# Reworked diagonal scratch buffer, and clamp and epsilon steps moved from GPSIMD to the Vector engine, in a hand-synchronised graph-attention kernel

A Trainium2 kernel in raw Bass, reviewed for correctness before it was run.

## The reference

~~~python
import numpy as np
import jax
import jax.numpy as jnp
def _softmax(x, axis=-1):
    return jax.nn.softmax(x, axis=axis)
def _gelu(x):
    return jax.nn.gelu(x, approximate=True)
def _silu(x):
    return jax.nn.silu(x)
def _sigmoid(x):
    return jax.nn.sigmoid(x)
def _layernorm(x, axis=-1, eps=1e-05):
    m = jnp.mean(x, axis=axis, keepdims=True)
    v = jnp.var(x, axis=axis, keepdims=True)
    return (x - m) / jnp.sqrt(v + eps)
def _scatter_add(tgt, idx, src, axis=0):
    return tgt.at[idx].add(src)
def _segment_sum(src, seg, n):
    return jax.ops.segment_sum(src, seg, n)
kernel_name = 'mk_adj_resnorm_d1_adj_r2_7bb461'
def setup_inputs(seed: int=0):
    np.random.seed(seed)
    _w = jnp.asarray
    def _rec_inputs():
        import jax
        import jax.numpy as jnp
        _gk = jax.random.key(seed)
        x = 7.22e-05 + 1 * jax.random.normal(jax.random.fold_in(_gk, 1), (16, 512, 512), jnp.float32)
        _w = (1.0 + jnp.arange(512, dtype=jnp.float32)) ** (-0.5)
        _w = _w / _w.mean()
        _pij = jnp.clip(0.0078125 * _w[:, None] * _w[None, :], 0.0, 1.0)
        _a = jax.random.uniform(jax.random.fold_in(_gk, 2), (512, 512)) < _pij
        _a = jnp.logical_or(_a, jnp.eye(512, dtype=bool))
        _af = _a.astype(jnp.float32)
        adj = _af
        return (x, adj)
    x, adj = _rec_inputs()
    def _L0_gnn_setup():
        import jax, jax.numpy as jnp
        import numpy as np
        EPS = 1e-08
        def _row_stochastic_causal(A, causal_mask):
            A = A * causal_mask
            deg = jnp.maximum(A.sum(axis=-1, keepdims=True), EPS)
            return A / deg
        key = jax.random.key(seed)
        k = jax.random.split(key, 5)
        B, N, D = (4, 1024, 512)
        s = 1.0 / np.sqrt(D)
        h = jax.random.normal(k[0], (B, N, D), dtype=jnp.float32)
        W_lang = jax.random.normal(k[1], (D, D), dtype=jnp.float32) * s
        W_grav = jax.random.normal(k[2], (D, D), dtype=jnp.float32) * s
        W_V = jax.random.normal(k[3], (D, D), dtype=jnp.float32) * s
        W_O = jax.random.normal(k[4], (D, D), dtype=jnp.float32) * s
        causal_mask = jnp.tril(jnp.ones((N, N), dtype=jnp.float32))
        gate_logit = jnp.zeros((), jnp.float32)
        log_sigma = jnp.zeros((), jnp.float32)
        return {'h': h, 'causal_mask': causal_mask, 'W_lang': W_lang, 'W_grav': W_grav, 'W_V': W_V, 'W_O': W_O, 'gate_logit': gate_logit, 'log_sigma': log_sigma}
    _L0_gnn_all = _L0_gnn_setup()
    _L0_gnn_in = {k: v for k, v in _L0_gnn_all.items() if k in ('W_lang', 'W_grav', 'W_V', 'W_O', 'gate_logit', 'log_sigma')}
    del _L0_gnn_all
    return {'x': x, 'adj': adj, 'L0_gnn_W_lang': _L0_gnn_in['W_lang'], 'L0_gnn_W_grav': _L0_gnn_in['W_grav'], 'L0_gnn_W_V': _L0_gnn_in['W_V'], 'L0_gnn_W_O': _L0_gnn_in['W_O'], 'L0_gnn_gate_logit': _L0_gnn_in['gate_logit'], 'L0_gnn_log_sigma': _L0_gnn_in['log_sigma']}
def reference(x, adj, L0_gnn_W_lang, L0_gnn_W_grav, L0_gnn_W_V, L0_gnn_W_O, L0_gnn_gate_logit, L0_gnn_log_sigma):
    import jax
    import jax.numpy as jnp
    def _L0_gnn_ref(h, causal_mask, W_lang, W_grav, W_V, W_O, gate_logit, log_sigma):
        import jax, jax.numpy as jnp
        import numpy as np
        EPS = 1e-08
        def _row_stochastic_causal(A, causal_mask):
            A = A * causal_mask
            deg = jnp.maximum(A.sum(axis=-1, keepdims=True), EPS)
            return A / deg
        z_l = jnp.einsum('bnd,ed->bne', h, W_lang)
        z_g = jnp.einsum('bnd,ed->bne', h, W_grav)
        v = jnp.einsum('bnd,ed->bne', h, W_V)
        N = h.shape[-2]
        not_eye = 1.0 - jnp.eye(N, dtype=h.dtype)
        zn = z_l / jnp.maximum(jnp.linalg.norm(z_l, axis=-1, keepdims=True), EPS)
        A_l = jnp.maximum(jnp.einsum('bnd,bmd->bnm', zn, zn), 0.0) * not_eye
        sq = jnp.sum(z_g * z_g, axis=-1, keepdims=True)
        d2 = jnp.maximum(sq + jnp.swapaxes(sq, -1, -2) - 2.0 * jnp.einsum('bnd,bmd->bnm', z_g, z_g), 0.0)
        sigma = jnp.exp(log_sigma)
        A_g = jnp.exp(-d2 / (2.0 * sigma * sigma)) * not_eye
        K_l = _row_stochastic_causal(A_l, causal_mask)
        K_g = _row_stochastic_causal(A_g, causal_mask)
        w_l = jax.nn.sigmoid(gate_logit)
        K = w_l * K_l + (1.0 - w_l) * K_g
        out = jnp.einsum('bnm,bmd->bnd', K, v)
        return jnp.einsum('bnd,ed->bne', out, W_O)
    x = _layernorm(x + _L0_gnn_ref(x, adj, L0_gnn_W_lang, L0_gnn_W_grav, L0_gnn_W_V, L0_gnn_W_O, L0_gnn_gate_logit, L0_gnn_log_sigma), axis=-1)
    return x
_drawn_inputs = setup_inputs
def setup_inputs(seed=0):
    import zlib
    import numpy as np
    out = dict(_drawn_inputs(seed))
    spreads = {}
    factors = {}
    for name, (base, spread) in spreads.items():
        noise = np.random.default_rng([zlib.crc32(name.encode()), seed]).standard_normal(out[name].shape)
        drawn = base * np.exp(spread * noise) if base else spread * noise
        out[name] = jnp.asarray(drawn.astype(out[name].dtype))
    for name, factor in factors.items():
        out[name] = (out[name] * factor).astype(out[name].dtype)
    return out
~~~

## The kernel before

This version failed with a data race:

~~~text
RaceCondition: Single-core race (core 0)
WRITE(diag_out) without proper synchronization with prior op WRITE(diag_out) which is DVE instruction #43, but this WRITE is only synchronized with DVE instructions through #39.
Prior Instruction I-2546 : DVE TensorScalarPtr wait:S[gg_rows]>=R[DVE_tmp_2543] out=[dt.float32@diag_out_set:[[128, 128], [1, 128]], dt.float32@hsq_set:[[4, 128], [1, 1]]] in=[dt.float32@g_bank0_set:[[512, 128], [1, 128]], 0.5, dt.float32@ident_set:[[128, 128], [1, 128]]] op0=AluOpType.mult reverse0=False op1=AluOpType.mult reverse1=False apply_transpose=False is_tensor_scalar_addr=False is_scalar_tensor_tensor=True is_tensor_tensor_scan=False negate_second_output=False  update:S[gg_diag]++1
Current Instruction I-2550 : DVE TensorScalarPtr wait:S[gg_rows]>=R[DVE_tmp_2547] out=[dt.float32@diag_out_set:[[128, 128], [1, 128]], dt.float32@hsq_set+1:[[4, 128], [1, 1]]] in=[dt.float32@g_bank1_set+128:[[512, 128], [1, 128]], 0.5, dt.float32@ident_set:[[128, 128], [1, 128]]] op0=AluOpType.mult reverse0=False op1=AluOpType.mult reverse1=False apply_transpose=False is_tensor_scalar_addr=False is_scalar_tensor_tensor=True is_tensor_tensor_scan=False negate_second_output=False  update:S[gg_diag]++1
~~~

~~~python
from contextlib import ExitStack
import concourse.bass as bass
from concourse import mybir
ALU = mybir.AluOpType
ACT = mybir.ActivationFunctionType
F32 = mybir.dt.float32
F32R = mybir.dt.float32r
P = 128
EPS_DEG = 1e-8
EPS_NORM = 1e-8
EPS_LN = 1e-5
RING = 3
G_BLOCKS = [(0, 1, 2), (1, 2, 3), (2, 3), (0, 3)]
OFF_BLOCKS = [(i, j) for i in range(4) for j in G_BLOCKS[i] if j != i]
PROLOGUE = ([("xT0", k) for k in range(4)] + [("wgT", k) for k in range(4)]
            + [("wlT", 0), ("wlT", 1), ("zg", 0), ("wlT", 2), ("zg", 1), ("wlT", 3), ("zg", 2), ("woT", 0),
               ("zg", 3), ("woT", 1), ("zl", 0), ("woT", 2), ("zl", 1), ("woT", 3), ("zl", 2)]
            + [("wvo", k) for k in range(4)] + [("zl", 3)]
            + [("u", k) for k in range(4)] + [("xT1", k) for k in range(4)])
class Order:
    def __init__(self, has_next, has_after):
        names = []
        if has_next:
            names += [("zg", i) for i in range(4)] + [("zl", i) for i in range(4)] + [("u", i) for i in range(3)]
        names += [("kT", 0)] + [("u", 3)] * has_next + [("kT", 1), ("out", 0)]
        names += [("xT", 0)] * has_after + [("kT", 2), ("out", 1)] + [("xT", 1)] * has_after
        names += [("kT", 3), ("out", 2)] + [("xT", 2)] * has_after + [("out", 3)] + [("xT", 3)] * has_after
        self.at = {name: n for n, name in enumerate(names)}
        split = [name for name in names if name[0] != "out"]
        self.hi = {name: n for n, name in enumerate(split)}
        self.tiles, self.splits = len(names), len(split)
def graph_attention(nc, x, adj, w_lang, w_grav, w_v, w_o, gate_logit, log_sigma, out):
    B, N, D = x.shape
    T = N // P
    assert N == D == 4 * P and B >= 4 and B % 2 == 0
    n_pro = len(PROLOGUE)
    inner = Order(True, True)
    assert n_pro % RING == 0 and inner.tiles % RING == 0
    x_rows = x.rearrange("b (t p) d -> b p t d", p=P)
    out_rows = out.rearrange("b (t p) d -> b t p d", p=P)
    def natural(w):
        return w.rearrange("(t p) d -> p t d", p=P)
    with ExitStack() as ctx:
        def sb(name, shape, dt=F32):
            return ctx.enter_context(nc.sbuf_tensor(name, shape, dt))
        def sem(name):
            return ctx.enter_context(nc.semaphore(name))
        def hi_lo(name):
            return sb(name + "_hi", [P, T, D], F32R), sb(name + "_lo", [P, T, D], F32R)
        wgT, wlT, wvo = hi_lo("wgT"), hi_lo("wlT"), hi_lo("wvo")
        xT, zg, zl, kT = hi_lo("xT"), hi_lo("zg"), hi_lo("zl"), hi_lo("kT")
        u = [hi_lo("u_even"), hi_lo("u_odd")]
        xt = sb("xt", [P, T, D])
        y = sb("y", [P, T, D])
        ag = sb("ag", [P, T, N])
        al = sb("al", [P, T, N])
        mask = sb("mask", [P, T, N])
        mask_r = sb("mask_r", [P, T, N])
        off = sb("off", [P, len(OFF_BLOCKS), P])
        hsq_row = sb("hsq_row", [P, N])
        r_row = sb("r_row", [P, N])
        ident = sb("ident", [P, P])
        diag_out = sb("diag_out", [P, P])
        hsq = sb("hsq", [P, T])
        nsq = sb("nsq", [P, T])
        nsq_max = sb("nsq_max", [P, T])
        r = sb("r", [P, T])
        sum_g = sb("sum_g", [P, T])
        sum_l = sb("sum_l", [P, T])
        deg = sb("deg", [P, 6, T])
        scale_g = sb("scale_g", [P, T])
        scale_l = sb("scale_l", [P, T])
        bn = sb("bn", [P, T, 6])
        mv = sb("mv", [P, T, 2])
        var_eps = sb("var_eps", [P, T])
        rstd = sb("rstd", [P, T])
        neg_half = sb("neg_half", [P, T])
        scal = sb("scal", [P, 12])
        gate_in, sig_in = scal[:, 0:1], scal[:, 1:2]
        gate_exp, sigma, gate_1p = scal[:, 2:3], scal[:, 3:4], scal[:, 4:5]
        w_l, w_g, sigma2, inv_sigma2 = scal[:, 5:6], scal[:, 6:7], scal[:, 7:8], scal[:, 8:9]
        wg_nat, wl_nat, wo_nat, wv_nat, wv, woT = al, ag, mask_r, y, u[1], kT
        g_bank = [ctx.enter_context(nc.psum_tensor(f"g_bank{i}", [P, N], F32)) for i in range(T)]
        ring = [ctx.enter_context(nc.psum_tensor(f"ring{i}", [P, N], F32)) for i in range(RING)]
        row_bank = ctx.enter_context(nc.psum_tensor("row_bank", [P, N], F32))
        xt_loaded, y_loaded, stored = sem("xt_loaded"), sem("y_loaded"), sem("stored")
        wg_loaded, wl_loaded, wo_loaded = sem("wg_loaded"), sem("wl_loaded"), sem("wo_loaded")
        wv_loaded, adj_loaded, scalars_loaded = sem("wv_loaded"), sem("adj_loaded"), sem("scalars_loaded")
        ident_cleared, ident_ready, mask_ready = sem("ident_cleared"), sem("ident_ready"), sem("mask_ready")
        neg_half_ready, scalar_exps, scalar_step = sem("neg_half_ready"), sem("scalar_exps"), sem("scalar_step")
        wv_hi, wv_split = sem("wv_hi"), sem("wv_split")
        stream_ready, hi_written, evacuated = sem("stream_ready"), sem("hi_written"), sem("evacuated")
        gg_rows, gg_diag, gg_off, gg_full = sem("gg_rows"), sem("gg_diag"), sem("gg_off"), sem("gg_full")
        gl_rows, gl_diag, gl_off, gl_full = sem("gl_rows"), sem("gl_diag"), sem("gl_off"), sem("gl_full")
        hsq_in_psum, hsq_row_ready = sem("hsq_in_psum"), sem("hsq_row_ready")
        r_clamped, r_ready, r_in_psum = sem("r_clamped"), sem("r_ready"), sem("r_in_psum")
        r_row_ready, mask_r_ready = sem("r_row_ready"), sem("mask_r_ready")
        exp_arg, exp_done, ag_masked, ag_scaled = sem("exp_arg"), sem("exp_done"), sem("ag_masked"), sem("ag_scaled")
        al_masked, k_ready = sem("al_masked"), sem("k_ready")
        deg_step = sem("deg_step")
        DEG_G, DEG_ALL = 3, 7
        bn_written, moments, var_ready, rstd_ready, y_done = (
            sem("bn_written"), sem("moments"), sem("var_ready"), sem("rstd_ready"), sem("y_done"))
        block = ctx.enter_context(nc.Block())
        def all_batches(engine, batch):
            with engine.Fori(0, (B - 2) // 2) as pair:
                for parity in range(2):
                    b = pair * 2 + parity
                    batch(b, True, True, parity, b * inner.tiles + n_pro, b * inner.splits + n_pro)
            n0, h0 = (B - 2) * inner.tiles + n_pro, (B - 2) * inner.splits + n_pro
            batch(B - 2, True, False, 0, n0, h0)
            last = Order(True, False)
            batch(B - 1, False, False, 1, n0 + last.tiles, h0 + last.splits)
        def bank_of(order_pos, has_after_or_last):
            return ring[(order_pos + has_after_or_last) % RING]
        def first_bank(has_next):
            return 0 if has_next else Order(True, False).tiles % RING
        @block.sync
        def _(sp):
            for half in range(2):
                rows = slice(half * T // 2, (half + 1) * T // 2)
                sp.dma_start(xt[:, rows, :], x_rows[0][:, rows, :]).then_inc(xt_loaded, 16)
            sp.dma_start(wl_nat[:, :, :], natural(w_lang)).then_inc(wl_loaded, 16)
            sp.dma_start(wv_nat[:, :, :], natural(w_v)).then_inc(wv_loaded, 16)
            sp.dma_start(mask[:, :, :], natural(adj)).then_inc(adj_loaded, 16)
            sp.wait_ge(stream_ready, 4)
            sp.dma_start(xt[:, :, :], x_rows[1]).then_inc(xt_loaded, 16)
            sp.wait_ge(wv_split, 1)
            sp.dma_start(y[:, :, :], x_rows[0]).then_inc(y_loaded, 16)
            def batch(b, has_next, has_after, parity, n0, h0):
                if has_after:
                    sp.wait_ge(stream_ready, n0)
                    sp.dma_start(xt[:, :, :], x_rows[b + 2]).then_inc(xt_loaded, 16)
                for i in range(T):
                    sp.wait_ge(y_done, b * T + (i + 1))
                    sp.dma_start(out_rows[b][i], y[:, i, :]).then_inc(stored, 16)
                if has_next:
                    sp.wait_ge(stored, b * (16 * T) + 16 * T)
                    sp.dma_start(y[:, :, :], x_rows[b + 1]).then_inc(y_loaded, 16)
            all_batches(sp, batch)
            sp.wait_ge(stored, 16 * T * B)
        @block.tensor
        def _(pe):
            def claim_bank(n):
                if not isinstance(n, int) or n >= RING:
                    pe.wait_ge(evacuated, n - (RING - 1))
            def transposed(bank, blocks):
                for j, blk in enumerate(blocks):
                    last = nc.tensor.transpose(bank[:, j * P:(j + 1) * P], blk, ident[:, :])
                last.then_inc(stream_ready, 1)
            def product(psum, left, right):
                for k in range(T):
                    (lh, ll), (rh, rl) = left(k), right(k)
                    nc.tensor.matmul(psum, lh, rh, start=k == 0, stop=False)
                    nc.tensor.matmul(psum, lh, rl, start=False, stop=False)
                    last = nc.tensor.matmul(psum, ll, rh, start=False, stop=k == T - 1)
                return last
            def column_block(pair, i):
                return lambda k: tuple(t[:, k, i * P:(i + 1) * P] for t in pair)
            def whole_row(pair):
                return lambda k: tuple(t[:, k, :] for t in pair)
            def project(bank, kind, i, u_next):
                if kind == "zg":
                    last = product(bank[:, :], column_block(wgT, i), whole_row(xT))
                elif kind == "zl":
                    last = product(bank[:, :], column_block(wlT, i), whole_row(xT))
                else:
                    last = product(bank[:, :], column_block(xT, i), whole_row(wvo))
                last.then_inc(stream_ready, 1)
            def gram_row(z, i, rows_done):
                step = G_BLOCKS[i][1] - G_BLOCKS[i][0]
                cols = slice(G_BLOCKS[i][0], G_BLOCKS[i][-1] + 1, step)
                psum = g_bank[i][:, :].rearrange("p (c n) -> p c n", n=P)[:, cols, :]
                right = [t[:, :, :].rearrange("p k (c n) -> p k c n", n=P) for t in z]
                product(psum, column_block(z, i), lambda k: tuple(t[:, k, cols, :] for t in right))\
                    .then_inc(rows_done, 1)
            def mirror(full):
                for s, (i, j) in enumerate(OFF_BLOCKS):
                    last = nc.tensor.transpose(g_bank[j][:, i * P:(i + 1) * P], off[:, s, :], ident[:, :])
                last.then_inc(full, 1)
            def column_as_row(col, done):
                for t in range(T):
                    last = nc.tensor.transpose(row_bank[:, t * P:(t + 1) * P],
                                               col[:, t:t + 1].to_broadcast([P, P]), ident[:, :])
                last.then_inc(done, 1)
            pe.wait_ge(ident_ready, 1)
            place = {name: n for n, name in enumerate(PROLOGUE)}
            for n, (kind, i) in enumerate(PROLOGUE):
                bank = ring[n % RING]
                claim_bank(n)
                if kind in ("xT0", "xT1", "wgT", "wlT", "woT"):
                    if i == 0:
                        pe.wait_ge(*{"xT0": (xt_loaded, 32), "xT1": (xt_loaded, 48), "wgT": (wg_loaded, 16),
                                     "wlT": (wl_loaded, 16), "woT": (wo_loaded, 16)}[kind])
                    src = {"xT0": xt, "xT1": xt, "wgT": wg_nat, "wlT": wl_nat, "woT": wo_nat}[kind]
                    transposed(bank, [src[:, j, i * P:(i + 1) * P] for j in range(T)])
                elif kind == "wvo":
                    if i == 0:
                        pe.wait_ge(wv_split, 1)
                        pe.wait_ge(evacuated, place[("woT", T - 1)] + 1)
                    product(bank[:, :], column_block(wv, i), whole_row(woT)).then_inc(stream_ready, 1)
                else:
                    if i == 0:
                        pe.wait_ge(evacuated, place[({"zg": "wgT", "zl": "wlT", "u": "wvo"}[kind], T - 1)] + 1)
                    project(bank, kind, i, 0)
            def batch(b, has_next, has_after, parity, n0, h0):
                order = Order(has_next, has_after)
                first = first_bank(has_next)
                def begin(name):
                    claim_bank(n0 + order.at[name])
                    return ring[(first + order.at[name]) % RING]
                def attend(i):
                    bank = begin(("kT", i))
                    pe.wait_ge(k_ready, b * T + (i + 1))
                    transposed(bank, [al[:, i, j * P:(j + 1) * P] for j in range(T)])
                def aggregate(i):
                    bank = begin(("out", i))
                    pe.wait_ge(evacuated, n0 + (order.at[("kT", i)] + 1))
                    kT_i = [t[:, i, :].rearrange("p (k n) -> p k n", n=P) for t in kT]
                    product(bank[:, :], lambda k: tuple(t[:, k, :] for t in kT_i), whole_row(u[parity]))\
                        .then_inc(stream_ready, 1)
                def transpose_x(i):
                    bank = begin(("xT", i))
                    if i == 0:
                        pe.wait_ge(xt_loaded, b * 16 + 64)
                    transposed(bank, [xt[:, j, i * P:(i + 1) * P] for j in range(T)])
                for i in range(T):
                    gram_row(zg, i, gg_rows)
                if has_next:
                    pe.wait_ge(evacuated, n0)
                    project(begin(("zg", 0)), "zg", 0, None)
                pe.wait_ge(gg_off, b * T + T)
                mirror(gg_full)
                column_as_row(hsq, hsq_in_psum)
                if has_next:
                    for i in range(1, T):
                        project(begin(("zg", i)), "zg", i, None)
                for i in range(T):
                    pe.wait_ge(exp_arg, b * T + (i + 1))
                    gram_row(zl, i, gl_rows)
                if has_next:
                    project(begin(("zl", 0)), "zl", 0, None)
                pe.wait_ge(gl_off, b * T + T)
                mirror(gl_full)
                pe.wait_ge(r_ready, b + 1)
                pe.wait_ge(hsq_row_ready, b + 1)
                column_as_row(r, r_in_psum)
                if has_next:
                    for i in range(1, T):
                        project(begin(("zl", i)), "zl", i, None)
                    for i in range(3):
                        project(begin(("u", i)), "u", i, None)
                attend(0)
                if has_next:
                    project(begin(("u", 3)), "u", 3, None)
                attend(1)
                for i in range(T):
                    aggregate(i)
                    if has_after:
                        transpose_x(i)
                    if i + 2 < T:
                        attend(i + 2)
            all_batches(pe, batch)
        @block.scalar
        def _(act):
            act.dma_start(wg_nat[:, :, :], natural(w_grav)).then_inc(wg_loaded, 16)
            act.dma_start(wo_nat[:, :, :], natural(w_o)).then_inc(wo_loaded, 16)
            act.dma_start(gate_in, gate_logit.to_broadcast([P, 1])).then_inc(scalars_loaded, 16)
            act.dma_start(sig_in, log_sigma.to_broadcast([P, 1])).then_inc(scalars_loaded, 16)
            def split_hi(bank, ready, pair, i):
                act.wait_ge(stream_ready, ready)
                nc.scalar.activation(pair[0][:, i, :], bank[:, :], ACT.Copy).then_inc(hi_written, 1)
            for n, (kind, i) in enumerate(PROLOGUE):
                pair = {"xT0": xT, "xT1": xT, "wgT": wgT, "wlT": wlT, "woT": woT, "wvo": wvo, "zg": zg,
                        "zl": zl, "u": u[0]}[kind]
                split_hi(ring[n % RING], n + 1, pair, i)
                if (kind, i) == ("wlT", 1):
                    act.wait_ge(wv_loaded, 16)
                    nc.scalar.activation(wv[0][:, :, :], wv_nat[:, :, :], ACT.Copy).then_inc(wv_hi, 1)
                if (kind, i) == ("zg", 1):
                    act.wait_ge(scalars_loaded, 32)
                    nc.scalar.activation(gate_exp, gate_in, ACT.Exp, scale=-1.0).then_inc(scalar_exps, 1)
                    nc.scalar.activation(sigma, sig_in, ACT.Exp).then_inc(scalar_exps, 1)
            def batch(b, has_next, has_after, parity, n0, h0):
                order = Order(has_next, has_after)
                first = first_bank(has_next)
                def hi(name, pair):
                    split_hi(ring[(first + order.at[name]) % RING], n0 + (order.at[name] + 1), pair, name[1])
                def copy_off(i, diag_read, done):
                    act.wait_ge(diag_read, b * T + (i + 1))
                    mine = [s for s, (a, _) in enumerate(OFF_BLOCKS) if a == i]
                    j0 = OFF_BLOCKS[mine[0]][1]
                    nc.scalar.activation(off[:, mine[0]:mine[-1] + 1, :],
                                         g_bank[i][:, j0 * P:(j0 + len(mine)) * P]
                                         .rearrange("p (c n) -> p c n", n=P), ACT.Copy).then_inc(done, 1)
                def exp_row(i):
                    act.wait_ge(exp_arg, b * T + (i + 1))
                    nc.scalar.activation(ag[:, i, :], ag[:, i, :], ACT.Exp, scale=inv_sigma2).then_inc(exp_done, 1)
                for i in range(T):
                    copy_off(i, gg_diag, gg_off)
                if has_next:
                    hi(("zg", 0), zg)
                act.wait_ge(hsq_in_psum, b + 1)
                nc.scalar.activation(hsq_row[:, :], row_bank[:, :], ACT.Copy).then_inc(hsq_row_ready, 1)
                if isinstance(b, int) or parity >= 0:
                    act.wait_ge(scalar_step, 5)
                exp_row(0)
                if has_next:
                    hi(("zg", 1), zg)
                exp_row(1)
                exp_row(2)
                if has_next:
                    hi(("zg", 2), zg)
                exp_row(3)
                if has_next:
                    hi(("zg", 3), zg)
                for i in range(T):
                    copy_off(i, gl_diag, gl_off)
                if has_next:
                    hi(("zl", 0), zl)
                act.wait_ge(r_in_psum, b + 1)
                nc.scalar.activation(r_row[:, :], row_bank[:, :], ACT.Copy).then_inc(r_row_ready, 1)
                if has_next:
                    hi(("zl", 1), zl)
                act.wait_ge(deg_step, b * DEG_ALL + DEG_G)
                for i in range(T):
                    nc.scalar.activation(ag[:, i, :], ag[:, i, :], ACT.Copy, scale=scale_g[:, i:i + 1])\
                        .then_inc(ag_scaled, 1)
                if has_next:
                    for i in range(2, T):
                        hi(("zl", i), zl)
                    for i in range(3):
                        hi(("u", i), u[1 - parity])
                hi(("kT", 0), kT)
                if has_next:
                    hi(("u", 3), u[1 - parity])
                hi(("kT", 1), kT)
                for i in range(T):
                    if has_after:
                        hi(("xT", i), xT)
                    if i + 2 < T:
                        hi(("kT", i + 2), kT)
            all_batches(act, batch)
        @block.vector
        def _(dve):
            def split_lo(bank, hi_count, pair, i):
                dve.wait_ge(hi_written, hi_count)
                nc.vector.tensor_tensor(pair[1][:, i, :], bank[:, :], pair[0][:, i, :].bitcast(F32),
                                        ALU.subtract).then_inc(evacuated, 1)
            for n, (kind, i) in enumerate(PROLOGUE):
                pair = {"xT0": xT, "xT1": xT, "wgT": wgT, "wlT": wlT, "woT": woT, "wvo": wvo, "zg": zg,
                        "zl": zl, "u": u[0]}[kind]
                split_lo(ring[n % RING], n + 1, pair, i)
                if (kind, i) == ("wlT", 1):
                    dve.wait_ge(wv_hi, 1)
                    nc.vector.tensor_tensor(wv[1][:, :, :], wv_nat[:, :, :], wv[0][:, :, :].bitcast(F32),
                                            ALU.subtract).then_inc(wv_split, 1)
                if (kind, i) == ("zg", 1):
                    dve.wait_ge(scalar_exps, 2)
                    nc.vector.tensor_scalar_add(gate_1p, gate_exp, 1.0).then_inc(scalar_step, 1)
                    nc.vector.tensor_tensor(sigma2, sigma, sigma, ALU.mult).then_inc(scalar_step, 1)
                    dve.wait_ge(scalar_step, 2)
                    nc.vector.reciprocal(w_l, gate_1p).then_inc(scalar_step, 1)
                    nc.vector.reciprocal(inv_sigma2, sigma2).then_inc(scalar_step, 1)
                    dve.wait_ge(scalar_step, 4)
                    nc.vector.tensor_scalar(w_g, w_l, -1.0, 1.0, ALU.mult, ALU.add).then_inc(scalar_step, 1)
            dve.wait_ge(scalar_step, 5)
            dve.wait_ge(ident_ready, 1)
            dve.wait_ge(mask_ready, 1)
            def batch(b, has_next, has_after, parity, n0, h0):
                order = Order(has_next, has_after)
                first = first_bank(has_next)
                def bank(name):
                    return ring[(first + order.at[name]) % RING]
                def lo(name, pair):
                    split_lo(bank(name), h0 + (order.hi[name] + 1), pair, name[1])
                def diagonal(i, rows_done, factor, col, done):
                    dve.wait_ge(rows_done, b * T + (i + 1))
                    nc.vector.scalar_tensor_tensor(
                        out=diag_out[:, :], in0=g_bank[i][:, i * P:(i + 1) * P], scalar=factor,
                        in1=ident[:, :], op0=ALU.mult, op1=ALU.mult, accum_out=col[:, i:i + 1]).then_inc(done, 1)
                def exponent(i):
                    nc.vector.scalar_tensor_tensor(
                        out=ag[:, i, :], in0=g_bank[i][:, :], scalar=hsq[:, i:i + 1], in1=hsq_row[:, :],
                        op0=ALU.subtract, op1=ALU.subtract).then_inc(exp_arg, 1)
                def mask_ag(i):
                    dve.wait_ge(exp_done, b * T + (i + 1))
                    nc.vector.scalar_tensor_tensor(
                        out=ag[:, i, :], in0=ag[:, i, :], scalar=1.0, in1=mask[:, i, :],
                        op0=ALU.min, op1=ALU.mult, accum_out=sum_g[:, i:i + 1]).then_inc(ag_masked, 1)
                def mask_al(i):
                    nc.vector.scalar_tensor_tensor(
                        out=al[:, i, :], in0=g_bank[i][:, :], scalar=0.0, in1=mask_r[:, i, :],
                        op0=ALU.max, op1=ALU.mult, accum_out=sum_l[:, i:i + 1]).then_inc(al_masked, 1)
                def combine(i):
                    dve.wait_ge(ag_scaled, b * T + (i + 1))
                    nc.vector.scalar_tensor_tensor(
                        out=al[:, i, :], in0=al[:, i, :], scalar=scale_l[:, i:i + 1], in1=ag[:, i, :],
                        op0=ALU.mult, op1=ALU.add).then_inc(k_ready, 1)
                def residual(i):
                    dve.wait_ge(stream_ready, n0 + (order.at[("out", i)] + 1))
                    nc.vector.tensor_tensor(y[:, i, :], bank(("out", i))[:, :], y[:, i, :], ALU.add)\
                        .then_inc(evacuated, 1)
                    dve.wait_ge(evacuated, n0 + (order.at[("out", i)] + 1))
                    nc.vector.bn_stats(bn[:, i, :], y[:, i, :]).then_inc(bn_written, 1)
                def statistics(i):
                    dve.wait_ge(bn_written, b * T + (i + 1))
                    nc.vector.bn_aggr(mv[:, i, :], bn[:, i, :]).then_inc(moments, 1)
                def normalise(i):
                    dve.wait_ge(rstd_ready, b * T + (i + 1))
                    nc.vector.tensor_scalar(y[:, i, :], y[:, i, :], mv[:, i, 0:1], rstd[:, i:i + 1],
                                            ALU.subtract, ALU.mult).then_inc(y_done, 1)
                for i in range(T):
                    diagonal(i, gg_rows, 0.5, hsq, gg_diag)
                if has_next:
                    lo(("zg", 0), zg)
                dve.wait_ge(gg_full, b + 1)
                dve.wait_ge(hsq_row_ready, b + 1)
                exponent(0)
                exponent(1)
                exponent(2)
                exponent(3)
                if has_next:
                    lo(("zg", 1), zg)
                mask_ag(0)
                mask_ag(1)
                if has_next:
                    lo(("zg", 2), zg)
                mask_ag(2)
                if has_next:
                    lo(("zg", 3), zg)
                mask_ag(3)
                dve.wait_ge(ag_masked, b * T + T)
                nc.vector.tensor_scalar_max(deg[:, 0, :], sum_g[:, :], EPS_DEG).then_inc(deg_step, 1)
                dve.wait_ge(deg_step, b * DEG_ALL + 1)
                nc.vector.reciprocal(deg[:, 1, :], deg[:, 0, :]).then_inc(deg_step, 1)
                dve.wait_ge(deg_step, b * DEG_ALL + 2)
                nc.vector.tensor_scalar_mul(scale_g[:, :], deg[:, 1, :], w_g).then_inc(deg_step, 1)
                for i in range(T):
                    diagonal(i, gl_rows, 1.0, nsq, gl_diag)
                if has_next:
                    for i in range(T):
                        lo(("zl", i), zl)
                dve.wait_ge(gl_full, b + 1)
                dve.wait_ge(mask_r_ready, b + 1)
                mask_al(0)
                mask_al(1)
                if has_next:
                    lo(("u", 0), u[1 - parity])
                mask_al(2)
                mask_al(3)
                dve.wait_ge(al_masked, b * T + T)
                nc.vector.tensor_tensor(deg[:, 2, :], sum_l[:, :], r[:, :], ALU.mult).then_inc(deg_step, 1)
                dve.wait_ge(deg_step, b * DEG_ALL + 4)
                nc.vector.tensor_scalar_max(deg[:, 3, :], deg[:, 2, :], EPS_DEG).then_inc(deg_step, 1)
                dve.wait_ge(deg_step, b * DEG_ALL + 5)
                nc.vector.reciprocal(deg[:, 4, :], deg[:, 3, :]).then_inc(deg_step, 1)
                dve.wait_ge(deg_step, b * DEG_ALL + 6)
                nc.vector.scalar_tensor_tensor(out=scale_l[:, :], in0=deg[:, 4, :], scalar=w_l, in1=r[:, :],
                                               op0=ALU.mult, op1=ALU.mult).then_inc(deg_step, 1)
                dve.wait_ge(deg_step, b * DEG_ALL + 7)
                combine(0)
                combine(1)
                if has_next:
                    lo(("u", 1), u[1 - parity])
                combine(2)
                combine(3)
                if has_next:
                    lo(("u", 2), u[1 - parity])
                lo(("kT", 0), kT)
                if has_next:
                    lo(("u", 3), u[1 - parity])
                lo(("kT", 1), kT)
                dve.wait_ge(y_loaded, b * 16 + 16)
                for i in range(T):
                    residual(i)
                    if has_after:
                        lo(("xT", i), xT)
                    statistics(i)
                    if i + 2 < T:
                        lo(("kT", i + 2), kT)
                    if i:
                        normalise(i - 1)
                normalise(T - 1)
            all_batches(dve, batch)
        @block.gpsimd
        def _(pool):
            nc.gpsimd.memset(ident[:, :], 0.0).then_inc(ident_cleared, 1)
            nc.gpsimd.memset(neg_half[:, :], -0.5).then_inc(neg_half_ready, 1)
            pool.wait_ge(ident_cleared, 1)
            nc.gpsimd.affine_select(out=ident[:, :], in_=ident[:, :], compare_op=ALU.not_equal, fill=1.0, base=0,
                                    pattern=[[-1, P]], channel_multiplier=1).then_inc(ident_ready, 1)
            pool.wait_ge(adj_loaded, 16)
            nc.gpsimd.affine_select(out=mask[:, :, :], in_=mask[:, :, :], compare_op=ALU.not_equal, fill=0.0,
                                    base=0, pattern=[[P, T], [-1, N]], channel_multiplier=1).then_inc(mask_ready, 1)
            pool.wait_ge(neg_half_ready, 1)
            pool.wait_ge(mask_ready, 1)
            def batch(b, has_next, has_after, parity, n0, h0):
                pool.wait_ge(gl_diag, b * T + T)
                nc.gpsimd.tensor_scalar_max(nsq_max[:, :], nsq[:, :], EPS_NORM * EPS_NORM).then_inc(r_clamped, 1)
                pool.wait_ge(r_clamped, b + 1)
                nc.gpsimd.tensor_tensor(r[:, :], nsq_max[:, :], neg_half[:, :], ALU.pow).then_inc(r_ready, 1)
                pool.wait_ge(r_row_ready, b + 1)
                nc.gpsimd.tensor_tensor(mask_r[:, :, :], mask[:, :, :],
                                        r_row[:, :].unsqueeze(1).to_broadcast([P, T, N]), ALU.mult)\
                    .then_inc(mask_r_ready, 1)
                for i in range(T):
                    pool.wait_ge(moments, b * T + (i + 1))
                    nc.gpsimd.tensor_scalar_add(var_eps[:, i:i + 1], mv[:, i, 1:2], EPS_LN).then_inc(var_ready, 1)
                    pool.wait_ge(var_ready, b * T + (i + 1))
                    nc.gpsimd.tensor_tensor(rstd[:, i:i + 1], var_eps[:, i:i + 1], neg_half[:, 0:1], ALU.pow)\
                        .then_inc(rstd_ready, 1)
            all_batches(pool, batch)
_INS = ["x", "adj", "L0_gnn_W_lang", "L0_gnn_W_grav", "L0_gnn_W_V", "L0_gnn_W_O", "L0_gnn_gate_logit",
        "L0_gnn_log_sigma"]
def kernel(**inputs):
    import numpy as _np
    import concourse.bacc as _bacc
    from concourse import mybir as _mybir
    from concourse.bass_utils import run_bass_kernel_spmd as _run
    nc = _bacc.Bacc("TRN2", target_bir_lowering=False, num_devices=1)
    arrays, args = {}, []
    for name in _INS:
        a = _np.ascontiguousarray(inputs[name])
        if a.ndim < 2:
            a = a.reshape(1, 1)
        arrays[f"in_{name}_dram"] = a
        args.append(nc.dram_tensor(f"in_{name}_dram", a.shape, _mybir.dt.from_np(a.dtype), kind="ExternalInput").ap())
    shape = arrays["in_x_dram"].shape
    args.append(nc.dram_tensor("out_0_dram", shape, _mybir.dt.float32, kind="ExternalOutput").ap())
    graph_attention(nc, *args)
    r = _run(nc, [arrays], core_ids=[0])
    return r.results[0]["out_0_dram"]
~~~

## The change

The kernel computes graph attention with residual and layer norm for 16 batches on raw Bass. Five engine streams are ordered only by semaphores, and each fp32 product is split into three float32r products. This version gives each of the four diagonal extractions its own slice of `diag_out`, so back-to-back Vector writes no longer overlap. It also moves the `nsq` clamp and the variance epsilon to the Vector engine, leaving only the power and `mask_r` work on GPSIMD in each batch. The Scalar engine's wait for the scalar constants moves ahead of the batch loop.

~~~diff
--- before.py
+++ after.py
@@ -59,9 +59,9 @@
         off = sb("off", [P, len(OFF_BLOCKS), P])
         hsq_row = sb("hsq_row", [P, N])
         r_row = sb("r_row", [P, N])
         ident = sb("ident", [P, P])
-        diag_out = sb("diag_out", [P, P])
+        diag_out = sb("diag_out", [P, T, P])
         hsq = sb("hsq", [P, T])
         nsq = sb("nsq", [P, T])
         nsq_max = sb("nsq_max", [P, T])
         r = sb("r", [P, T])
@@ -110,10 +110,8 @@
             n0, h0 = (B - 2) * inner.tiles + n_pro, (B - 2) * inner.splits + n_pro
             batch(B - 2, True, False, 0, n0, h0)
             last = Order(True, False)
             batch(B - 1, False, False, 1, n0 + last.tiles, h0 + last.splits)
-        def bank_of(order_pos, has_after_or_last):
-            return ring[(order_pos + has_after_or_last) % RING]
         def first_bank(has_next):
             return 0 if has_next else Order(True, False).tiles % RING
         @block.sync
         def _(sp):
@@ -280,8 +278,9 @@
                 if (kind, i) == ("zg", 1):
                     act.wait_ge(scalars_loaded, 32)
                     nc.scalar.activation(gate_exp, gate_in, ACT.Exp, scale=-1.0).then_inc(scalar_exps, 1)
                     nc.scalar.activation(sigma, sig_in, ACT.Exp).then_inc(scalar_exps, 1)
+            act.wait_ge(scalar_step, 5)
             def batch(b, has_next, has_after, parity, n0, h0):
                 order = Order(has_next, has_after)
                 first = first_bank(has_next)
                 def hi(name, pair):
@@ -301,10 +300,8 @@
                 if has_next:
                     hi(("zg", 0), zg)
                 act.wait_ge(hsq_in_psum, b + 1)
                 nc.scalar.activation(hsq_row[:, :], row_bank[:, :], ACT.Copy).then_inc(hsq_row_ready, 1)
-                if isinstance(b, int) or parity >= 0:
-                    act.wait_ge(scalar_step, 5)
                 exp_row(0)
                 if has_next:
                     hi(("zg", 1), zg)
                 exp_row(1)
@@ -376,9 +373,9 @@
                     split_lo(bank(name), h0 + (order.hi[name] + 1), pair, name[1])
                 def diagonal(i, rows_done, factor, col, done):
                     dve.wait_ge(rows_done, b * T + (i + 1))
                     nc.vector.scalar_tensor_tensor(
-                        out=diag_out[:, :], in0=g_bank[i][:, i * P:(i + 1) * P], scalar=factor,
+                        out=diag_out[:, i, :], in0=g_bank[i][:, i * P:(i + 1) * P], scalar=factor,
                         in1=ident[:, :], op0=ALU.mult, op1=ALU.mult, accum_out=col[:, i:i + 1]).then_inc(done, 1)
                 def exponent(i):
                     nc.vector.scalar_tensor_tensor(
                         out=ag[:, i, :], in0=g_bank[i][:, :], scalar=hsq[:, i:i + 1], in1=hsq_row[:, :],
@@ -403,10 +400,13 @@
                         .then_inc(evacuated, 1)
                     dve.wait_ge(evacuated, n0 + (order.at[("out", i)] + 1))
                     nc.vector.bn_stats(bn[:, i, :], y[:, i, :]).then_inc(bn_written, 1)
                 def statistics(i):
+                    dve.wait_ge(mask_ready, 1)
                     dve.wait_ge(bn_written, b * T + (i + 1))
                     nc.vector.bn_aggr(mv[:, i, :], bn[:, i, :]).then_inc(moments, 1)
+                    dve.wait_ge(moments, b * T + (i + 1))
+                    nc.vector.tensor_scalar_add(var_eps[:, i:i + 1], mv[:, i, 1:2], EPS_LN).then_inc(var_ready, 1)
                 def normalise(i):
                     dve.wait_ge(rstd_ready, b * T + (i + 1))
                     nc.vector.tensor_scalar(y[:, i, :], y[:, i, :], mv[:, i, 0:1], rstd[:, i:i + 1],
                                             ALU.subtract, ALU.mult).then_inc(y_done, 1)
@@ -437,8 +437,10 @@
                 dve.wait_ge(deg_step, b * DEG_ALL + 2)
                 nc.vector.tensor_scalar_mul(scale_g[:, :], deg[:, 1, :], w_g).then_inc(deg_step, 1)
                 for i in range(T):
                     diagonal(i, gl_rows, 1.0, nsq, gl_diag)
+                dve.wait_ge(gl_diag, b * T + T)
+                nc.vector.tensor_scalar_max(nsq_max[:, :], nsq[:, :], EPS_NORM * EPS_NORM).then_inc(r_clamped, 1)
                 if has_next:
                     for i in range(T):
                         lo(("zl", i), zl)
                 dve.wait_ge(gl_full, b + 1)
@@ -495,19 +497,15 @@
                                     base=0, pattern=[[P, T], [-1, N]], channel_multiplier=1).then_inc(mask_ready, 1)
             pool.wait_ge(neg_half_ready, 1)
             pool.wait_ge(mask_ready, 1)
             def batch(b, has_next, has_after, parity, n0, h0):
-                pool.wait_ge(gl_diag, b * T + T)
-                nc.gpsimd.tensor_scalar_max(nsq_max[:, :], nsq[:, :], EPS_NORM * EPS_NORM).then_inc(r_clamped, 1)
                 pool.wait_ge(r_clamped, b + 1)
                 nc.gpsimd.tensor_tensor(r[:, :], nsq_max[:, :], neg_half[:, :], ALU.pow).then_inc(r_ready, 1)
                 pool.wait_ge(r_row_ready, b + 1)
                 nc.gpsimd.tensor_tensor(mask_r[:, :, :], mask[:, :, :],
                                         r_row[:, :].unsqueeze(1).to_broadcast([P, T, N]), ALU.mult)\
                     .then_inc(mask_r_ready, 1)
                 for i in range(T):
-                    pool.wait_ge(moments, b * T + (i + 1))
-                    nc.gpsimd.tensor_scalar_add(var_eps[:, i:i + 1], mv[:, i, 1:2], EPS_LN).then_inc(var_ready, 1)
                     pool.wait_ge(var_ready, b * T + (i + 1))
                     nc.gpsimd.tensor_tensor(rstd[:, i:i + 1], var_eps[:, i:i + 1], neg_half[:, 0:1], ALU.pow)\
                         .then_inc(rstd_ready, 1)
             all_batches(pool, batch)
~~~

## The check

The check is the build for the chip, then a run in the instruction-level simulator with its race detector on. The run must end, and the outputs must be finite and agree with the reference within bounds. The ways it can end:

A. it passes
B. a data race: two accesses to the same memory (SBUF, PSUM or DRAM) that nothing orders, a PSUM bank conflict among them
C. a semaphore race: a wait that different increments can meet, or an increment or clear that is not ordered with a wait and can change what the wait sees
D. deadlock or hang: instructions wait on each other for ever, whether the build finds the cycle, the simulator stops, or the run times out
E. NaN or inf turns up in an output or on the way
F. wrong values: finite, but they differ from the reference by more than the check allows
G. a read of memory that was never written or still holds another tile's data, or an access out of bounds
H. the build refuses the kernel: no space, an operand or instruction that the hardware rules do not allow, or a check of the builder such as low-precision accumulation
I. the chip stops the program with an error

## The review, before the run

**Reported race.** `out=diag_out[:, i, :]` makes the four writes of one pass disjoint. The slices are reused by the `gl` pass. In between, Vector waits on `gg_full`, which follows PE's `gg_off` wait and ACT's `gg_diag` waits, and then on its own `ag_masked`. The next batch's `gg` pass comes after the new `dve.wait_ge(gl_diag, b * T + T)`. All reuses are ordered.

**Moved clamp.** `nsq` is read after the `gl_diag` self-wait. `nsq_max` goes to Pool through `r_clamped >= b + 1`, with one increment per batch. It is overwritten a batch later, after Vector has waited on `mask_r_ready`, which is later in Pool's order than the read. Pool no longer needs its `gl_diag` wait to overwrite `r` and `mask_r`: `r_clamped` follows every earlier Vector read, and Vector's `gl_rows` waits cover PE's read of `r`.

**Moved epsilon.** `mv` is written, `moments` is waited on, then `var_eps` is written and `var_ready` released. Counts are T per batch on both sides. Pool's read of `var_eps[:, i]` finishes before `rstd_ready`, which `normalise` waits on before the next batch. Pool's overwrite of `rstd` follows the old `normalise` through `var_ready`. The extra `mask_ready` wait is already satisfied.

**Deadlock around the new order.** `nsq_max` is issued before the four `lo(("zl", i))`. This matters because `zl1` needs ACT past `r_in_psum`, hence PE past `r_ready`, hence Pool past `r_clamped`. That chain is free. PE's `zl3` at position 7 needs `evacuated >= n0 + 5`, which `lo(("zl", 0))` gives. ACT's early `scalar_step >= 5` depends only on Vector's prologue, and ACT's two exponentials are issued before it.

**Ring counts.** The prologue has 36 tiles, an inner batch 24 tiles and 20 splits, and batch 14 has 20 and 16. The last batch starts at 392, and 392 % 3 = 2 matches `first_bank(False)`. Its `h0` of 332 equals 36 + 14·20 + 16. PE, ACT and Vector visit tiles in the order of `names`, so `stream_ready`, `hi_written` and `evacuated` mean what their waits assume. Claiming tile n waits for n − 2 evacuations, which frees tile n − 3.

**PSUM.** There are 4 + 3 + 1 banks, all eight. `g_bank[i]` passes gram, diagonal, `copy_off`, mirror, exponent, each behind a semaphore. `gl` rows wait on `exp_arg`; the next batch's rows follow `k_ready` for all four combines. `row_bank` is protected by `hsq_row_ready`, and across batches through `mask_r_ready` and `k_ready`. Mirror transposes clear bits but keep data, as the Trainium skill page "PSUM — Partial Sum Buffer" states, and nothing accumulates on those blocks afterwards. `G_BLOCKS` plus mirrors covers all 16 blocks.

**DMA buffers.** `xt` is reloaded after `stream_ready >= n0`, and PE waits for `b * 16 + 64`. `y` is reloaded only after all four stores, at `b * 64 + 64`. Full totals are awaited, so partial DMA increments cannot satisfy a wait. Aliases (`al`, `ag`, `mask_r`, `y`, `u[1]`, `kT`) are overwritten only after PE's last prologue read or `wv_split`.

**Space.** Twenty-four 8 KiB tensors take 196608 bytes. `off`, the two rows, `ident`, the larger `diag_out` and the small tiles bring it to about 206.8 kB per partition. The "SBUF — State Buffer" page gives about 208 KiB usable, or 212992 bytes.

**Numerics.** The exponent equals −d2/2. Off-diagonal terms underflow to zero and the degree clamps keep reciprocals finite. `deg_step` advances seven per batch and its waits match. The hi/lo split keeps cosines accurate for rows with few neighbours.

**Least trusted place.** `diagonal` and the masks with `accum_out` while `op1` is `ALU.mult`. The result is right only if the accumulator sums, and no successful run shown confirms it. GPSIMD `pow` is likewise unproven past the earlier stop.

Chances: A 82%, B 6%, C 1%, D 2%, E 1%, F 5%, G 1%, H 1%, I 1%.

Forecast: A

## The result

The version passed the check.

## Why

**The reported race.** The earlier run stopped on two Vector writes to `diag_out`. Their only waits were on `gg_rows`, which says nothing about the previous Vector write. With `out=diag_out[:, i, :]` the four writes of a pass touch four different slices, so no order among them is needed. Enlarging the tensor while keeping one slice in the call would have left the same race.

**Reuse of each slice.** The `gl` pass writes the same slices again. Before it, Vector waits on `gg_full >= b + 1`. PE raises that after `pe.wait_ge(gg_off, b * T + T)`, and ACT raises `gg_off` after `act.wait_ge(diag_read, b * T + (i + 1))`, so all four `gg` diagonals have completed. The next batch's `gg` pass follows `dve.wait_ge(gl_diag, b * T + T)` on Vector itself.

**The moved clamp.** That same `gl_diag` wait orders the four accumulator writes of `nsq` before `tensor_scalar_max`. Without it the clamp would read columns that nothing orders, since program order on Vector did not satisfy the detector in the earlier run. `nsq_max` is overwritten a batch later. By then Vector has waited on `mask_r_ready`, which Pool raises after its read and after waiting on `r_row_ready`.

**Its position.** In Vector's code the clamp comes first and the `lo(("zl", i), zl)` loop second. `lo(("zl", 1))` needs ACT's `hi(("zl", 1))` and PE's projection of `zl` 1, and PE issues that projection after `pe.wait_ge(r_ready, b + 1)`. Pool raises `r_ready` only after `r_clamped`. A clamp placed below the loop would have left Vector waiting at `lo(("zl", 1))` for work that depends on an increment later in its own stream. Pool's old clamp did not depend on Vector's position in this way.

**The moved epsilon.** `dve.wait_ge(moments, b * T + (i + 1))` separates `bn_aggr` from the add that reads `mv[:, i, 1:2]`. The Trainium skill page "VectorE: DVE Perf Modes" reports that a small statistic read by the next Vector instruction without a semaphore can be stale. `var_ready` rises T times a batch, and Pool waits for `b * T + (i + 1)`.

**`rstd` across batches.** Pool overwrites `rstd[:, i]` after the new `var_ready`. That increment comes later in Vector's stream than the old `normalise`, and Vector's own waits cover `normalise` as well. The chain is `y_done`, SP's stores, `stored`, the reload of `y`, then `dve.wait_ge(y_loaded, b * 16 + 16)`, which precedes the new `statistics`.

**The scalar wait.** ACT's `scalar_step` wait now stands once before the loop. The value is reached in Vector's prologue and never falls, so once is enough.

**Space.** `diag_out` grows by 1536 bytes. The tensors sum to 206784 bytes per partition, and the build accepted them.

**What stays open.** The pass shows that `accum_out` gives good enough values in `sum_l` and `pow` in `rstd`. `nsq` and `r` are tested less, because the row normalisation of `K_l` cancels any factor common to all of `r`. The `hsq` path is tested weakly too. Squared distances are near 1024 for these inputs, so correct off-diagonal exponentials underflow to zero and a moderate error in `hsq` would not show. The extra `mask_ready` wait in `statistics` repeats one that Vector makes before its batches. Nothing shows whether moving the two steps off GPSIMD was needed: the `diag_out` change alone was not run.

## On a chip

The pass does not show that float32r rounding in the hi/lo split, GPSIMD `pow` or ScalarE's `Exp` give the same numbers on a chip, nor how fast the kernel runs. This rests on nothing shown: every run above is in the simulator.

## The review in hindsight

The forecast was right. The deciding step was to treat the slices as cured within a pass and then look for the reuse between passes, naming the `gg_full`, `gg_off`, `gg_diag` chain. It also saw that the clamp stands before the four `lo(("zl", i))` calls and why that order matters.

One closure was brief: "Pool's overwrite of `rstd` follows the old `normalise` through `var_ready`." It relies on Vector's later increment standing after its earlier `normalise`. The earlier race message does not refuse that: it counts Vector's instructions as a prefix, "through #39", and refused only a second Vector write with no wait covering the first. The conclusion also holds through `y_done`, `stored` and `y_loaded`, whose waits are in the printed code.

The doubt over `accum_out` was fair before the run. The pass settles it for `sum_l`, and only loosely for `nsq` and `hsq`.

## What to carry to other kernels

When a scratch output is split into slices to cure a race between neighbouring writes, also find the wait that orders each slice's next use in a later pass or trip. When a step moves to another engine, add a wait on that engine's own producer, and check that the step stands before any instruction that needs its result through other engines. Program order between two Vector instructions did not satisfy the race detector here: the later one needed a wait that covers the earlier one. What an increment covers is a separate question: in this kernel `transposed` releases four transposes through an increment on the last alone, and it passed.
